# A change to a kernel

A Trainium2 kernel in raw Bass. Each change is traced through the code before it is run; then its result is given, and at the end why.

## The inputs

From the reference program:

~~~python
kernel_name = 'mk_cond_seq_d2_seqx_r8_6b625c'
~~~

The reference program's inputs, by name, type and shape:

~~~text
x: float32 [16, 128, 144]
cond_1152: float32 [16, 144]
L0_cond_Wq: float32 [144, 144]
L0_cond_Wk: float32 [144, 144]
L0_cond_Wv: float32 [144, 144]
L0_cond_Wp: float32 [144, 144]
L0_cond_bp: float32 [144]
L0_cond_W1: float32 [144, 576]
L0_cond_b1: float32 [576]
L0_cond_W2: float32 [576, 144]
L0_cond_b2: float32 [144]
L0_cond_Wa: float32 [144, 864]
L0_cond_ba: float32 [864]
L1_cond_W_qkv: float32 [144, 432]
L1_cond_b_qkv: float32 [432]
L1_cond_W_proj: float32 [144, 144]
L1_cond_b_proj: float32 [144]
L1_cond_W_fc1: float32 [144, 576]
L1_cond_b_fc1: float32 [576]
L1_cond_W_fc2: float32 [576, 144]
L1_cond_b_fc2: float32 [144]
L1_cond_W_ada: float32 [144, 864]
L1_cond_b_ada: float32 [864]
~~~

## The kernel

This version passes the check below. Parts that the changes do not touch are left out, as marked.

~~~python
from contextlib import ExitStack
import concourse.bass as bass
from concourse import mybir
F32 = mybir.dt.float32
F16 = mybir.dt.float16
BF16 = mybir.dt.bfloat16
ALU = mybir.AluOpType
ACT = mybir.ActivationFunctionType
AX_X = mybir.AxisListType.X
B, T, D = 16, 128, 144
H = 16
HD = D // H
FF = 4 * D
EPS = 1e-6
PAIRS = B // 4
TOK = 2 * T
NJ, NG = 4, 4
SLOT = 128 // NJ
# ... lines 19 to 24 stand in the diff
QK, VC = 2 * NG * 128, D
WCOLS = QK + VC + FF
WS = 16.0
HALF = D // 2
FCH = (FF + 127) // 128
# ... lines 30 to 37 stand in the diff
    return pair * per_pair + k
def wait(eng, sem, value):
    if not (isinstance(value, int) and value <= 0):
        eng.wait_ge(sem, value)
def two_layer_kernel(nc, x, c_rep, w_cat, w_proj, w_fc2, w_ada, wmask, qkmask, batch_sel, out):
    ctx = ExitStack()
    with ctx:
        def sb(name, shape, dt):
            return ctx.enter_context(nc.sbuf_tensor(name, shape, dt))
        def sem(name):
            return ctx.enter_context(nc.semaphore(name))
# ... lines 49 to 51 left out
        ident16 = sb("ident16", [128, 128], F16)
        identb = sb("identb", [128, 128], BF16)
        causal = sb("causal", [128, NG, 128], BF16)
# ... lines 55 to 57 left out
        qkmask_sb = sb("qkmask_sb", [128, 2], F32)
        c_sb = sb("c_sb", [HALF + 1, 2, MREP], F32)
        sc_sb = sb("sc_sb", [HALF + 1, 2, MREP], F32)
        w_raw = sb("w_raw", [KR, CH, WCOLS], F32)
        w_t = sb("w_t", [KR, WCOLS], F16)
        w16 = [sb(f"w16_{l}", [KR, CH, WCOLS], F16) for l in range(2)]
        wp_sb = [sb(f"wp_sb{l}", [HALF + 1, 2, D], F32) for l in range(2)]
        w2_sb = [sb(f"w2_sb{l}", [128, FCH, D], F32) for l in range(2)]
        wa_sb = [sb(f"wa_sb{l}", [HALF + 1, 2, MOD], F32) for l in range(2)]
# ... lines 67 to 69 left out
        x_in = [sb(f"x_in{l}", [128, 2, D], F32) for l in range(2)]
        x_mid = [sb(f"x_mid{l}", [128, 2, D], F32) for l in range(2)]
        x_next = [sb(f"x_next{l}", [128, 2, D], F32) for l in range(2)]
        x_fin = [sb(f"x_fin{l}", [128, 2, D], F32) for l in range(2)]
        gated = [sb(f"gated{l}", [128, 2, D], F32) for l in range(2)]
# ... lines 75 to 80 left out
        ln_t = [sb(f"ln_t{l}", [128, 2, D], F32) for l in range(2)]
        ln_h = [sb(f"ln_h{l}", [128, 2, D], F32) for l in range(2)]
        h_cat = [sb(f"h_cat{l}", [128, 2, CAT], F16) for l in range(2)]
        hT = [sb(f"hT{l}", [KR, CH, TOK], F16) for l in range(2)]
        v_aug = [sb(f"v_aug{l}", [128, 2, H, HD + 1], F32) for l in range(2)]
        qk_lo = [sb(f"qk_lo{l}", [128, 4, 2 * TOK], F16) for l in range(2)]
        qkT = [sb(f"qkT{l}", [128, 2 * NG, TOK], F16) for l in range(2)]
# ... lines 88 to 94 stand in the diff
        onT = [sb(f"onT{l}", [HALF + 1, 2, 2, 128], F32) for l in range(2)]
        ffT = [sb(f"ffT{l}", [128, FCH, TOK], F32) for l in range(2)]
        ps = [ctx.enter_context(nc.psum_tensor(f"ps{l}", [128, 4, 512], F32)) for l in range(2)]
        const_in, sel_in, c_in = sem("const_in"), sem("sel_in"), sem("c_in")
        wraw_in = per_layer(sem, "wraw_in")
        wa_in, wp_in = per_layer(sem, "wa_in"), per_layer(sem, "wp_in")
# ... lines 101 to 108 left out
        mod_ps = per_layer(sem, "mod_ps")
# ... lines 110 to 116 left out
        hi_done = per_layer(sem, "hi_done")
        hcat_ok = per_layer(sem, "hcat_ok")
        hT_ps = per_layer(sem, "hT_ps")
        hT_sb = per_layer(sem, "hT_sb")
        v_ps, v_sb = per_layer(sem, "v_ps"), per_layer(sem, "v_sb")
        qk_ps = per_layer(sem, "qk_ps")
        qk_hi = per_layer(sem, "qk_hi")
        qk_ok = per_layer(sem, "qk_ok")
        s_ps = per_layer(sem, "s_ps")
        mx_ok = per_layer(sem, "mx_ok")
        mneg_ok = per_layer(sem, "mneg_ok")
        mT_ps, mT_sb = per_layer(sem, "mT_ps"), per_layer(sem, "mT_sb")
        m_moved = [[sem(f"m_moved{l}{b}") for b in range(2)] for l in range(2)]
        st_ps = per_layer(sem, "st_ps")
        exp_ok = per_layer(sem, "exp_ok")
        cut_begun = per_layer(sem, "cut_begun")
        cut_ok = per_layer(sem, "cut_ok")
        av_ps = per_layer(sem, "av_ps")
        o_sb = per_layer(sem, "o_sb")
        on_ps = per_layer(sem, "on_ps")
        rden_ok = per_layer(sem, "rden_ok")
        on_ok = per_layer(sem, "on_ok")
        onT_ps, onT_sb = per_layer(sem, "onT_ps"), per_layer(sem, "onT_sb")
        pj_ps = per_layer(sem, "pj_ps")
        gated_ok = per_layer(sem, "gated_ok")
        xmid_ok = per_layer(sem, "xmid_ok")
        f_ps, f_sb = per_layer(sem, "f_ps"), per_layer(sem, "f_sb")
# ... lines 144 to 166 stand in the diff
            sp.dma_start(wmask_sb[:, :], wmask).then_inc(const_in, 16)
            sp.dma_start(qkmask_sb[:, :], qkmask).then_inc(const_in, 16)
            sp.dma_start(selc[:, :], batch_sel).then_inc(sel_in, 16)
            for st in range(2):
                sp.sem_inc(y_stored[st], 16)
            for l in range(2):
                sp.dma_start(wa_sb[l][:, :, :], w_ada[l]).then_inc(wa_in[l], 16)
                if l == 1:
                    sp.wait_ge(w_ok[0], CH)
# ... lines 176 to 188 stand in the diff
            turns(sp, step)
            for st in range(2):
                sp.wait_ge(y_stored[st], at(PAIRS, 16, 16))
        @block.gpsimd
        def _(pool):
            nc.gpsimd.memset(ident[:, :], 0.0).then_inc(zeroed, 1)
            nc.gpsimd.memset(causal[:, :, :], 0.0).then_inc(zeroed, 1)
            nc.gpsimd.memset(minus_half[:, :], -0.5).then_inc(zeroed, 1)
            nc.gpsimd.memset(eps_sb[:, :], EPS).then_inc(zeroed, 1)
            pool.wait_ge(zeroed, 4)
            nc.gpsimd.affine_select(out=ident[:, :], in_=ident[:, :], compare_op=ALU.not_equal, fill=1.0,
# ... lines 200 to 224 stand in the diff
        def _(act):
            act.wait_ge(c_in, 16)
            act.wait_ge(ones_ok, 1)
            nc.scalar.activation(sc_sb[0:HALF, :, :], c_sb[0:HALF, :, :], ACT.Silu).then_inc(silu_ok, 1)
            act.wait_ge(ident_ok, 2)
            nc.scalar.copy(ident16[:, :], ident[:, :]).then_inc(consts_ok, 1)
            nc.scalar.copy(identb[:, :], ident[:, :]).then_inc(consts_ok, 1)
            act.wait_ge(const_in, 32)
            for l in range(2):
                act.wait_ge(ada_ps[l], 1)
                nc.scalar.copy(mod_f[l][:, :].rearrange("p (a n) -> p a n", a=2),
                               ps[l][0:MREP, 0:2, 0:MOD // 2]).then_inc(ada_sb[l], 1)
                act.wait_ge(wraw_in[l], 16)
                for k in range(CH):
                    if CH * l + k > 0:
# ... lines 240 to 248 stand in the diff
                        wait(act, f_ps[st], at(turn, 3, 0))
                    else:
                        act.wait_ge(qk_ps[st], at(turn, 4, 4))
                        act.wait_ge(v_ps[st], at(turn, 1, 1))
# ... lines 253 to 309 stand in the diff
            nc.vector.memset(sc_sb[:, :, :], 1.0).then_inc(ones_ok, 1)
            for l in range(2):
                nc.vector.memset(h_cat[l][:, :, 3 * D:CAT], 1.0).then_inc(ones_ok, 1)
                nc.vector.memset(v_aug[l][:, :, :, HD], 1.0).then_inc(ones_ok, 1)
                nc.vector.memset(o_nat[l][:, :, :, HALF], 1.0).then_inc(ones_ok, 1)
                nc.vector.memset(ffT[l][64:128, FCH - 1, :], 1.0).then_inc(ones_ok, 1)
# ... lines 316 to 318 left out
            def modulation(l):
                f, r, p = mod_f[l], mod_r, mod_b[l]
                if l == 1:
                    dve.wait_ge(mod_ok[0], 1)
                dve.wait_ge(ada_sb[l], 1)
                scales = f[:, :].rearrange("p (a s n) -> p a s n", a=2, s=3)[:, :, 1, :]
                nc.vector.tensor_scalar(scales, scales, 1.0, None, ALU.add).then_inc(ada_one[l], 1)
                dve.wait_ge(ada_one[l], 1)
                nc.vector.tensor_copy(p[:, :], f[:, :]).then_inc(ada_split[l], 1)
                dve.wait_ge(ada_split[l], 1)
                for q in (32, 64):
                    nc.vector.tensor_tensor(r[q:q + 32, :], f[q:q + 32, :], p[q:q + 32, :],
                                            ALU.subtract).then_inc(ada_split[l], 1)
                dve.wait_ge(ada_split[l], 3)
                for q in (32, 64):
                    nc.vector.tensor_copy(p[q:q + 32, :], r[q:q + 32, :]).then_inc(ada_split[l], 1)
                dve.wait_ge(ada_split[l], 5)
                nc.vector.tensor_tensor(f[64:96, :], r[64:96, :], p[64:96, :],
                                        ALU.subtract).then_inc(ada_split[l], 1)
                dve.wait_ge(ada_split[l], 6)
                nc.vector.tensor_copy(p[64:96, :], f[64:96, :]).then_inc(mod_ok[l], 1)
            for l in range(2):
                modulation(l)
                for k in range(CH):
# ... lines 343 to 349 stand in the diff
                dve.sem_inc(aggr_begun[st], 1)
                for b in range(2):
                    nc.vector.bn_aggr(out=mv[st][:, b, :], in_=stats[st][:, b, :]).then_inc(mv_done[st], 1)
                dve.wait_ge(mv_done[st], at(turn, 4, 2 * n + 2))
                dve.wait_ge(mod_ps[st], at(turn, 2, n + 1))
                for b in range(2):
# ... lines 356 to 372 stand in the diff
                nc.vector.tensor_copy(gated[st][:, :, :],
                                      ps[st][:, 1, 0:2 * D].rearrange("p (b d) -> p b d", b=2)).then_inc(gated_ok[st], 1)
                dve.wait_ge(gated_ok[st], at(turn, 4, 2 * n + 1))
                nc.vector.tensor_tensor(gated[st][:, :, :], ps[st][:, 0, 0:2 * D].rearrange("p (b d) -> p b d", b=2),
# ... lines 377 to 411 stand in the diff
                    dve.wait_ge(rden_ok[st], at(turn, 2, b + 1))
                    wait(dve, onT_ps[st], at(turn, 2, 0))
                    for c in range(2):
                        hs = slice(c * H // 2, (c + 1) * H // 2)
                        nc.vector.tensor_tensor(
# ... lines 417 to 428 stand in the diff
                    else:
                        dve.wait_ge(y_stored[st], at(it, 16, 16))
                        residual(st, turn, 1, x_mid[st], x_fin[st], xout_ok[st])
            turns(dve, step)
        @block.tensor
        def _(pe):
            pe.wait_ge(silu_ok, 1)
            for l in range(2):
                pe.wait_ge(wa_in[l], 16)
                for n in range(2):
                    for c in range(2):
                        last = nc.tensor.matmul(ps[l][0:MREP, n, 0:MOD // 2], sc_sb[:, c, :],
                                                wa_sb[l][:, c, n * MOD // 2:(n + 1) * MOD // 2],
                                                start=(c == 0), stop=(c == 1))
                last.then_inc(ada_ps[l], 1)
# ... lines 444 to 446 left out
            def modulation(layer, st, it, at_b, cols):
                for b in range(2):
                    n = cols.stop - cols.start
                    last = nc.tensor.matmul(at_b(b), sel[:, bass.ds(first_row(st, it) + b, 1), :].rearrange("p a t -> p (a t)"),
                                            mod_b[layer][:, cols], start=True, stop=True)
                return last
            def transpose_h(st, bank):
                dst = ps[st][0:KR, bank, :].bitcast(F16).rearrange("p (c t) -> p c t", c=CH)
                for b in range(2):
                    for c in range(CH):
                        last = nc.tensor.transpose(dst[:, c, b * T:(b + 1) * T],
                                                   h_cat[st][:, b, c * KR:(c + 1) * KR], ident16[:, :])
                return last
            def stacked(out, layer, st, cols):
                for c in range(CH):
                    last = nc.tensor.matmul(out, w16[layer][:, c, cols], hT[st][:, c, :], start=(c == 0), stop=(c == CH - 1))
                return last
            def q_and_k(layer, st, gp):
                for n in range(2):
                    g = 2 * gp + n
# ... lines 467 to 506 stand in the diff
            def by_query(st, b):
                for g in range(NG):
                    last = nc.tensor.transpose(ps[st][:, 3 - b, g * 128:(g + 1) * 128], oT[st][:, g, :], ident[:, :])
                last.then_inc(on_ps[st], 1)
            def by_channel(st, b):
                for c in range(2):
# ... lines 513 to 532 stand in the diff
                        for c in range(CH):
# ... lines 534 to 620 stand in the diff
                    for b in range(2):
                        for m in range(FCH):
                            rows = 128 if m < FCH - 1 else FLAST + 1
                            last = nc.tensor.matmul(ps[st][:, 0, b * D:(b + 1) * D], ffT[st][0:rows, m, b * T:(b + 1) * T],
                                                    w2_sb[layer][0:rows, m, :], start=(m == 0), stop=(m == FCH - 1))
                    last.then_inc(y_ps[st], 1)
            turns(pe, step)
def _layout(inputs):
    import numpy as np
    f = {k: np.asarray(v) for k, v in inputs.items()}
    def slots(w, third):
        w = w.reshape(-1, NG, NJ, HD)
        o = np.zeros((w.shape[0], NG, NJ, SLOT), w.dtype)
        for p in range(3):
            o[..., p * HD:(p + 1) * HD] = w
        o[..., MROW] = third
        return o.reshape(w.shape[0], -1)
    def cat(wq, wk, wv, w1, bq, bk, bv, b1):
# ... lines 639 to 641 left out
        rows = np.concatenate([w, w, w, hi, lo, np.zeros((CAT - 3 * D - 2, WCOLS), w.dtype)], axis=0)
        return np.ascontiguousarray(rows.reshape(CH, KR, WCOLS).transpose(1, 0, 2))
    def halves(w, bias):
        o = np.zeros((HALF + 1, 2, w.shape[1]), w.dtype)
        o[:HALF] = w.reshape(2, HALF, -1).transpose(1, 0, 2)
        o[HALF, 0] = bias
        return o
    def hidden(w, bias):
        o = np.zeros((FCH * 128, w.shape[1]), w.dtype)
        o[:FF] = w
        o[FF] = bias
        return np.ascontiguousarray(o.reshape(FCH, 128, -1).transpose(1, 0, 2))
    z = np.zeros(D, np.float32)
# ... lines 655 to 661 left out
    a["w_fc2_0"] = hidden(f["L0_cond_W2"], f["L0_cond_b2"])
    a["w_fc2_1"] = hidden(f["L1_cond_W_fc2"], f["L1_cond_b_fc2"])
# ... lines 664 to 666 left out
    c_rep = np.zeros((HALF + 1, 2, MREP), c.dtype)
    for p in range(3):
        c_rep[:HALF, :, 32 * p:32 * p + B] = c.T.reshape(2, HALF, B).transpose(1, 0, 2)
    a["c_rep"] = c_rep
    r = np.arange(CAT).reshape(CH, KR).T
    low = ((r >= D) & (r < 2 * D)) | (r == 3 * D + 1)
    a["wmask"] = np.ascontiguousarray(np.where(low, WS, 0.0).astype(np.float32))
    slot = np.arange(128) % SLOT
    q_low = (slot >= 2 * HD) & (slot < 3 * HD)
    k_low = (slot >= HD) & (slot < 2 * HD)
    a["qkmask"] = np.stack([np.where(q_low, 1 / WS, 0.0), np.where(k_low, 1 / WS, 0.0)], axis=1).astype(np.float32)
    a["batch_sel"] = (np.arange(MREP)[:, None] % 32 == np.arange(B)[None]).astype(np.float32)
    return a
def kernel(**inputs):
# ... lines 681 to 687 left out
    out = nc.dram_tensor("out_dram", (B, T, D), F32, kind="ExternalOutput").ap()
# ... lines 689 to 693 left out
~~~

## The check

Each version is built for the chip and then run in the instruction-level simulator with its race detector on. The run must end, and the outputs must be finite and agree with the reference within bounds. A version can fail by a data race, a semaphore race, a deadlock, NaN or inf, wrong values, a read of memory that it has not written, or a refusal by the build. The simulator fills memory that was never written with NaN and refuses most reads of bytes that still belong to an earlier tile.

## Change 1, to the kernel above

~~~diff
--- before.py
+++ after.py
@@ -19,6 +19,8 @@
 PARTS = 3 * HD
 MROW = PARTS
 MS = 64.0
+UNITS = 2 * NJ
+NPROB = 4
 CH = 4
 KR = 109
 CAT = CH * KR
@@ -30,8 +32,19 @@
 FLAST = FF - 128 * (FCH - 1)
 MOD = 6 * D
 MREP = 96
-STEPS = 19
-LAG = 9
+WAY = ([("norm_stats", 0, 0.0), ("norm_rows", 0, 2.0), ("norm_parts", 0, 3.0), ("turn_h", 0, 4.2), ("v", 0, 6.0)]
+       + [("qk", i, 7.0 + i) for i in range(4)]
+       + [("score", i, 11.5 + 0.65 * i) for i in range(8)]
+       + [("maxima", 0, 15.0), ("maxima", 1, 17.7)]
+       + [("weight", i, 18.5 + 0.7 * i) for i in range(8)]
+       + [("value", i, 20.5 + 0.7 * i) for i in range(8)]
+       + [("values_out", 0, 23.2), ("values_out", 1, 26.0)]
+       + [("by_query", 0, 24.5), ("by_channel", 0, 26.0), ("by_query", 1, 26.7), ("by_channel", 1, 28.2)]
+       + [("project", 0, 29.5), ("norm_stats", 1, 31.5), ("norm_rows", 1, 33.5), ("norm_parts", 1, 34.5)]
+       + [("turn_h", 1, 35.7)] + [("hidden", i, 37.5 + i) for i in range(3)]
+       + [("mlp_out", 0, 41.0)])
+SPAN = 45.0
+LAG = 22.5
 def first_row(stream, pair):
     return 2 * (PAIRS * stream + pair)
 def at(pair, per_pair, k):
@@ -88,7 +101,7 @@
         mx = [sb(f"mx{l}", [128, 2, NJ, NG], F32) for l in range(2)]
         mneg = [sb(f"mneg{l}", [128, 2, NG, NJ], F16) for l in range(2)]
         mrow = [[sb(f"mrow{l}{b}", [NJ, NG, 128], F16) for b in range(2)] for l in range(2)]
-        probs = [[sb(f"probs{l}{k}", [128, 2, NG, 128], F32) for k in range(2)] for l in range(2)]
+        probs = [sb(f"probs{l}", [128, NPROB, NG, 128], F32) for l in range(2)]
         oT = [sb(f"oT{l}", [128, NG, 128], F32) for l in range(2)]
         rden = [sb(f"rden{l}", [128, 2, H], F32) for l in range(2)]
         o_nat = [sb(f"o_nat{l}", [128, 2, 2, HALF + 1], F32) for l in range(2)]
@@ -144,23 +157,21 @@
         y_ps = per_layer(sem, "y_ps")
         xout_ok = per_layer(sem, "xout_ok")
         block = ctx.enter_context(nc.Block())
+        lead = [(t + l * SPAN, 0, l, name, k) for l in range(2) for name, k, t in WAY]
+        follow = [(t + LAG, 1, l, name, k) for t, _, l, name, k in lead]
+        within = sorted(lead + [e for e in follow if e[0] < 2 * SPAN])
+        over = sorted((t - 2 * SPAN, st, l, name, k) for t, st, l, name, k in follow if t >= 2 * SPAN)
         def turns(eng, step):
-            def go(s, st, it):
-                layer, k = s // STEPS, s % STEPS
-                step(k, layer, st, it, 2 * it + layer)
-            for s in range(2 * STEPS):
-                go(s, 0, 0)
-                if s >= LAG:
-                    go(s - LAG, 1, 0)
+            for _, st, l, name, k in within:
+                step(name, k, l, st, 0, l)
             with eng.Fori(1, PAIRS) as i:
-                for s in range(2 * STEPS):
-                    go(s, 0, i)
-                    if s < LAG:
-                        go(2 * STEPS - LAG + s, 1, i - 1)
+                for t, st, l, name, k in sorted(within + [(t, 2, l, name, k) for t, _, l, name, k in over]):
+                    if st == 2:
+                        step(name, k, l, 1, i - 1, 2 * (i - 1) + l)
                     else:
-                        go(s - LAG, 1, i)
-            for s in range(LAG):
-                go(2 * STEPS - LAG + s, 1, PAIRS - 1)
+                        step(name, k, l, st, i, 2 * i + l)
+            for _, st, l, name, k in over:
+                step(name, k, l, st, PAIRS - 1, 2 * (PAIRS - 1) + l)
         @block.sync
         def _(sp):
             sp.dma_start(c_sb[:, :, :], c_rep).then_inc(c_in, 16)
@@ -176,13 +187,13 @@
                 sp.dma_start(w_raw[:, :, :], w_cat[l]).then_inc(wraw_in[l], 16)
                 sp.dma_start(wp_sb[l][:, :, :], w_proj[l]).then_inc(wp_in[l], 16)
                 sp.dma_start(w2_sb[l][:, :, :], w_fc2[l]).then_inc(wp_in[l], 16)
-            def step(s, layer, st, it, turn):
-                if s in (7, 8):
-                    b = s - 7
+            def step(stage, k, layer, st, it, turn):
+                if stage == "maxima":
+                    b = k
                     sp.wait_ge(mT_sb[st], at(turn, 2, b + 1))
                     sp.dma_start(qkT[st][MROW:128:SLOT, 0:NG, b * T:(b + 1) * T],
                                  mrow[st][b][:, :, :]).then_inc(m_moved[st][b], 16)
-                if s == 18 and layer == 1:
+                if stage == "mlp_out" and layer == 1:
                     sp.wait_ge(xout_ok[st], at(turn, 1, 1))
                     sp.dma_start(out[bass.ds(first_row(st, it), 2), :, :].rearrange("b t d -> t b d"),
                                  x_fin[st][:, :, :]).then_inc(y_stored[st], 16)
@@ -200,25 +211,24 @@
                                     base=0, pattern=[[-1, 128]], channel_multiplier=1).then_inc(ident_ok, 1)
             nc.gpsimd.affine_select(out=causal[:, :, :], in_=causal[:, :, :], compare_op=ALU.is_ge, fill=-1e30,
                                     base=0, pattern=[[0, NG], [-1, 128]], channel_multiplier=1).then_inc(ident_ok, 1)
-            def step(s, layer, st, it, turn):
-                if s == 0 and layer == 0:
+            def step(stage, k, layer, st, it, turn):
+                if stage == "norm_stats" and k == 0 and layer == 0:
                     wait(pool, xmid_ok[st], at(turn, 1, -1))
                     pool.dma_start(x_in[st][:, :, :],
                                    x[bass.ds(first_row(st, it), 2), :, :].rearrange("b t d -> t b d")
                                    ).then_inc(x_loaded[st], 16)
-                if s in (0, 15):
-                    n = 0 if s == 0 else 1
+                if stage == "norm_stats":
+                    n = k
                     pool.wait_ge(mv_done[st], at(turn, 4, 2 * n + 2))
                     nc.gpsimd.tensor_tensor(veps[st][:, :], mv[st][:, :, 1], eps_sb[:, :], ALU.add).then_inc(veps_done[st], 1)
                     pool.wait_ge(veps_done[st], at(turn, 2, n + 1))
                     nc.gpsimd.tensor_tensor(rstd[st][:, :], veps[st][:, :], minus_half[:, :], ALU.pow).then_inc(rstd_done[st], 1)
-                if 8 <= s < 12 and layer == 0:
-                    u = s - 8
-                    pool.wait_ge(exp_ok[st], at(turn, 4, u + 1))
+                if stage == "weight" and layer == 0:
+                    pool.wait_ge(exp_ok[st], at(turn, UNITS, k + 1))
                     pool.sem_inc(cut_begun[st], 1)
-                    p = probs[st][u % 2][:, :, :, :].rearrange("k j g q -> k (j g) q")
+                    p = probs[st][:, k % NPROB, :, :]
                     nc.gpsimd.affine_select(out=p, in_=p, compare_op=ALU.is_ge, fill=0.0, base=0,
-                                            pattern=[[0, 2 * NG], [1, 128]],
+                                            pattern=[[0, NG], [1, 128]],
                                             channel_multiplier=-1).then_inc(cut_ok[st], 1)
             turns(pool, step)
         @block.scalar
@@ -240,9 +250,9 @@
                         act.wait_ge(w_ok[(CH * l + k - 1) // CH], (CH * l + k - 1) % CH + 1)
                     nc.scalar.activation(w_t[:, :], w_raw[:, k, :], ACT.Copy,
                                          scale=wmask_sb[:, k:k + 1]).then_inc(w_lo[l], 1)
-            def step(s, layer, st, it, turn):
-                if s in (1, 16):
-                    n = 0 if s == 1 else 1
+            def step(stage, k, layer, st, it, turn):
+                if stage == "turn_h":
+                    n = k
                     bank = 2 if n == 0 else 0
                     act.wait_ge(hT_ps[st], at(turn, 2, n + 1))
                     if n == 0:
@@ -253,57 +263,54 @@
                     nc.scalar.copy(hT[st][:, :, :],
                                    ps[st][0:KR, bank, :].bitcast(F16).rearrange("p (c t) -> p c t", c=CH)
                                    ).then_inc(hT_sb[st], 1)
-                if s == 2:
+                if stage == "v":
                     act.wait_ge(v_ps[st], at(turn, 1, 1))
-                    wait(act, av_ps[st], at(turn, 4, 0))
+                    wait(act, av_ps[st], at(turn, UNITS, 0))
                     nc.scalar.activation(v_aug[st][:, :, :, 0:HD],
                                          ps[st][:, 3, 0:2 * D].rearrange("p (b h d) -> p b h d", b=2, h=H),
                                          ACT.Copy, scale=1.0 / WS).then_inc(v_sb[st], 1)
-                if s in (2, 3):
-                    for gp in (0, 1) if s == 2 else (2, 3):
-                        act.wait_ge(qk_ps[st], at(turn, 4, gp + 1))
-                        wait(act, qk_ok[st], at(turn, 4, 0))
-                        nc.scalar.activation(qk_lo[st][:, gp, :], ps[st][:, gp, :], ACT.Copy,
-                                             scale=qkmask_sb[:, gp // 2:gp // 2 + 1]).then_inc(qk_hi[st], 1)
-                if s in (7, 8):
-                    b = s - 7
+                if stage == "qk":
+                    act.wait_ge(qk_ps[st], at(turn, 4, k + 1))
+                    wait(act, qk_ok[st], at(turn, 4, 0))
+                    nc.scalar.activation(qk_lo[st][:, k, :], ps[st][:, k, :], ACT.Copy,
+                                         scale=qkmask_sb[:, k // 2:k // 2 + 1]).then_inc(qk_hi[st], 1)
+                if stage == "maxima":
+                    b = k
                     act.wait_ge(mT_ps[st], at(turn, 2, b + 1))
                     wait(act, m_moved[st][b], at(turn, 16, 0))
                     nc.scalar.copy(mrow[st][b][:, :, :],
-                                   ps[st][0:NJ, 2 + b, 0:256].bitcast(F16).rearrange("p (g q) -> p g q", g=NG)
+                                   ps[st][0:NJ, 3 - b, 0:256].bitcast(F16).rearrange("p (g q) -> p g q", g=NG)
                                    ).then_inc(mT_sb[st], 1)
-                if 8 <= s < 12:
-                    u = s - 8
-                    act.wait_ge(st_ps[st], at(turn, 4, u + 1))
-                    wait(act, av_ps[st], at(turn, 4, max(u - 1, 0)))
-                    nc.scalar.activation(probs[st][u % 2][:, :, :, :],
-                                         ps[st][:, 0:2, :].rearrange("p j (g q) -> p j g q", g=NG),
+                if stage == "weight":
+                    act.wait_ge(st_ps[st], at(turn, UNITS, k + 1))
+                    wait(act, av_ps[st], at(turn, UNITS, k + 1 - NPROB))
+                    nc.scalar.activation(probs[st][:, k % NPROB, :, :],
+                                         ps[st][:, k % 2, :].rearrange("p (g q) -> p g q", g=NG),
                                          ACT.Exp, scale=float(HD) ** -0.5).then_inc(exp_ok[st], 1)
-                if s in (10, 12):
-                    b = 0 if s == 10 else 1
-                    act.wait_ge(av_ps[st], at(turn, 4, 2 * b + 2))
+                if stage == "values_out":
+                    b = k
+                    act.wait_ge(av_ps[st], at(turn, UNITS, NJ * (b + 1)))
                     wait(act, on_ps[st], at(turn, 2, b))
                     nc.scalar.copy(oT[st][:, :, :],
                                    ps[st][:, 2, :].rearrange("p (g q) -> p g q", g=NG)).then_inc(o_sb[st], 1)
-                if s in (12, 14):
-                    b = 0 if s == 12 else 1
+                if stage == "by_channel":
+                    b = k
                     act.wait_ge(onT_ps[st], at(turn, 2, b + 1))
                     wait(act, pj_ps[st], at(turn, 1, 0))
                     nc.scalar.copy(onT[st][:, b, :, :],
                                    ps[st][0:HALF + 1, 3 - b, 0:256].rearrange("p (c q) -> p c q", c=2)
                                    ).then_inc(onT_sb[st], 1)
-                if s == 17:
+                if stage == "hidden":
                     func = ACT.Silu if layer == 0 else ACT.Gelu_apprx_tanh
+                    act.wait_ge(f_ps[st], at(turn, 3, k + 1))
                     wait(act, y_ps[st], at(turn, 1, 0))
-                    for k in range(3):
-                        act.wait_ge(f_ps[st], at(turn, 3, k + 1))
-                        if k < 2:
-                            o = ffT[st][:, 2 * k:2 * k + 2, :]
-                            i = ps[st][:, 1 + k, :].rearrange("p (c t) -> p c t", c=2)
-                        else:
-                            o = ffT[st][0:FLAST, FCH - 1, :]
-                            i = ps[st][0:FLAST, 3, 0:TOK]
-                        nc.scalar.activation(o, i, func, scale=1.0 / WS).then_inc(f_sb[st], 1)
+                    if k < 2:
+                        o = ffT[st][:, 2 * k:2 * k + 2, :]
+                        i = ps[st][:, 1 + k, :].rearrange("p (c t) -> p c t", c=2)
+                    else:
+                        o = ffT[st][0:FLAST, FCH - 1, :]
+                        i = ps[st][0:FLAST, 3, 0:TOK]
+                    nc.scalar.activation(o, i, func, scale=1.0 / WS).then_inc(f_sb[st], 1)
             turns(act, step)
         @block.vector
         def _(dve):
@@ -343,7 +350,7 @@
                     dve.wait_ge(w_lo[l], k + 1)
                     nc.vector.scalar_tensor_tensor(out=w16[l][:, k, :], in0=w_raw[:, k, :], scalar=WS,
                                                    in1=w_t[:, :], op0=ALU.mult, op1=ALU.subtract).then_inc(w_ok[l], 1)
-            def layer_norm(st, turn, n, x_sb, mod_at):
+            def norm_stats(st, turn, n, x_sb, mod_at):
                 for b in range(2):
                     nc.vector.bn_stats(out=stats[st][:, b, :], in_=x_sb[:, b, :]).then_inc(st_done[st], 1)
                 dve.wait_ge(st_done[st], at(turn, 4, 2 * n + 2))
@@ -356,17 +363,19 @@
                     nc.vector.scalar_tensor_tensor(out=ln_t[st][:, b, :], in0=x_sb[:, b, :], scalar=mv[st][:, b, 0:1],
                                                    in1=mod_at(b)[:, D:2 * D], op0=ALU.subtract,
                                                    op1=ALU.mult).then_inc(t_done[st], 1)
+            def norm_rows(st, turn, n, mod_at):
                 dve.wait_ge(rstd_done[st], at(turn, 2, n + 1))
                 for b in range(2):
                     dve.wait_ge(t_done[st], at(turn, 4, 2 * n + b + 1))
                     nc.vector.scalar_tensor_tensor(out=ln_h[st][:, b, :], in0=ln_t[st][:, b, :],
                                                    scalar=rstd[st][:, b:b + 1], in1=mod_at(b)[:, 0:D],
                                                    op0=ALU.mult, op1=ALU.add).then_inc(h_done[st], 1)
+            def norm_parts(st, turn, n):
                 dve.wait_ge(h_done[st], at(turn, 4, 2 * n + 2))
                 wait(dve, hT_ps[st], at(turn, 2, n))
-                for k in range(2):
-                    nc.vector.tensor_copy(h_cat[st][:, :, k * D:(k + 1) * D], ln_h[st][:, :, :]).then_inc(hi_done[st], 1)
-                dve.wait_ge(hi_done[st], at(turn, 4, 2 * n + 2))
+                for p in range(2):
+                    nc.vector.tensor_copy(h_cat[st][:, :, p * D:(p + 1) * D], ln_h[st][:, :, :]).then_inc(hi_done[st], 1)
+                dve.wait_ge(hi_done[st], at(turn, 4, 2 * n + 1))
                 nc.vector.tensor_tensor(h_cat[st][:, :, 2 * D:3 * D], ln_h[st][:, :, :], h_cat[st][:, :, 0:D],
                                         ALU.subtract).then_inc(hcat_ok[st], 1)
             def residual(st, turn, n, x_sb, x_out, done):
@@ -377,35 +386,40 @@
                                         gated[st][:, :, :], ALU.mult).then_inc(gated_ok[st], 1)
                 dve.wait_ge(gated_ok[st], at(turn, 4, 2 * n + 2))
                 nc.vector.tensor_tensor(x_out[:, :, :], x_sb[:, :, :], gated[st][:, :, :], ALU.add).then_inc(done, 1)
-            def step(s, layer, st, it, turn):
-                if s == 0:
-                    if layer == 0:
+            def step(stage, k, layer, st, it, turn):
+                x_sb = ((x_in, x_next)[layer], x_mid)[k % 2][st]
+                first = 2 * k
+                if stage == "norm_stats":
+                    if k == 1:
+                        dve.wait_ge(xmid_ok[st], at(turn, 1, 1))
+                    elif layer == 0:
                         dve.wait_ge(x_loaded[st], at(it, 16, 16))
                     else:
                         dve.wait_ge(xout_ok[st], at(turn, 1, 0))
-                    layer_norm(st, turn, 0, (x_in, x_next)[layer][st], lambda b: ps[st][:, b, :])
-                if s in (2, 3):
-                    for gp in (0, 1) if s == 2 else (2, 3):
-                        dve.wait_ge(qk_hi[st], at(turn, 4, gp + 1))
-                        wait(dve, st_ps[st], at(turn, 4, 0))
-                        nc.vector.scalar_tensor_tensor(
-                            out=qkT[st][:, 2 * gp:2 * gp + 2, :].rearrange("p g t -> p (g t)"),
-                            in0=ps[st][:, gp, :], scalar=1.0 / WS, in1=qk_lo[st][:, gp, :],
-                            op0=ALU.mult, op1=ALU.subtract).then_inc(qk_ok[st], 1)
-                if 4 <= s < 8:
-                    u = s - 4
-                    b, half = u // 2, u % 2
-                    dve.wait_ge(s_ps[st], at(turn, 4, u + 1))
-                    nc.vector.tensor_reduce(mx[st][:, b, 2 * half:2 * half + 2, :],
-                                            ps[st][:, 0:2, :].rearrange("p j (g k) -> p j g k", g=NG),
+                    norm_stats(st, turn, k, x_sb, lambda b: ps[st][:, first + b, :])
+                if stage == "norm_rows":
+                    norm_rows(st, turn, k, lambda b: ps[st][:, first + b, :])
+                if stage == "norm_parts":
+                    norm_parts(st, turn, k)
+                if stage == "qk":
+                    dve.wait_ge(qk_hi[st], at(turn, 4, k + 1))
+                    wait(dve, st_ps[st], at(turn, UNITS, 0))
+                    nc.vector.scalar_tensor_tensor(
+                        out=qkT[st][:, 2 * k:2 * k + 2, :].rearrange("p g t -> p (g t)"),
+                        in0=ps[st][:, k, :], scalar=1.0 / WS, in1=qk_lo[st][:, k, :],
+                        op0=ALU.mult, op1=ALU.subtract).then_inc(qk_ok[st], 1)
+                if stage == "score":
+                    b, j = k // NJ, k % NJ
+                    dve.wait_ge(s_ps[st], at(turn, UNITS, k + 1))
+                    nc.vector.tensor_reduce(mx[st][:, b, j, :], ps[st][:, k % 4, :].rearrange("p (g k) -> p g k", g=NG),
                                             AX_X, ALU.max).then_inc(mx_ok[st], 1)
-                    if half == 1:
-                        dve.wait_ge(mx_ok[st], at(turn, 4, u + 1))
+                    if j == NJ - 1:
+                        dve.wait_ge(mx_ok[st], at(turn, UNITS, k + 1))
                         wait(dve, mT_ps[st], at(turn, 2, 0))
                         nc.vector.tensor_scalar(mneg[st][:, b, :, :], mx[st][:, b, :, :].rearrange("p j g -> p g j"),
                                                 -1.0 / MS, None, ALU.mult).then_inc(mneg_ok[st], 1)
-                if s in (11, 13):
-                    b = 0 if s == 11 else 1
+                if stage == "by_query":
+                    b = k
                     dve.wait_ge(on_ps[st], at(turn, 2, b + 1))
                     heads = ps[st][:, 3 - b, :].rearrange("p (h s) -> p h s", h=H)
                     nc.vector.reciprocal(out=rden[st][:, b, :], in_=heads[:, :, HD]).then_inc(rden_ok[st], 1)
@@ -417,12 +431,10 @@
                             o_nat[st][:, b, c, 0:HALF].rearrange("p (h d) -> p h d", d=HD), heads[:, hs, 0:HD],
                             rden[st][:, b, hs].unsqueeze(2).broadcast_to([128, H // 2, HD]),
                             ALU.mult).then_inc(on_ok[st], 1)
-                if s == 15:
+                if stage == "project":
                     dve.wait_ge(pj_ps[st], at(turn, 1, 1))
                     residual(st, turn, 0, (x_in, x_next)[layer][st], x_mid[st], xmid_ok[st])
-                    dve.wait_ge(xmid_ok[st], at(turn, 1, 1))
-                    layer_norm(st, turn, 1, x_mid[st], lambda b: ps[st][:, 2 + b, :])
-                if s == 18:
+                if stage == "mlp_out":
                     dve.wait_ge(y_ps[st], at(turn, 1, 1))
                     if layer == 0:
                         residual(st, turn, 1, x_mid[st], x_next[st], xout_ok[st])
@@ -467,40 +479,33 @@
                     last = stacked(ps[st][:, gp, n * TOK:(n + 1) * TOK], layer, st, slice(g * 128, (g + 1) * 128))
                 last.then_inc(qk_ps[st], 1)
             def scores(layer, st, u):
-                b, half = u // 2, u % 2
+                b, r = u // NJ, SLOT * (u % NJ)
                 ts = slice(b * T, (b + 1) * T)
                 if layer == 0:
-                    for jj in range(2):
-                        nc.tensor.matmul(ps[st][:, jj, :], identb[:, :], causal[:, :, :], start=True, stop=False,
-                                         skip_group_check=True)
+                    nc.tensor.matmul(ps[st][:, u % 4, :], identb[:, :], causal[:, :, :], start=True, stop=False,
+                                     skip_group_check=True)
                 for g in range(NG):
-                    for jj in range(2):
-                        r = SLOT * (2 * half + jj)
-                        last = nc.tensor.matmul(ps[st][:, jj, g * 128:(g + 1) * 128], qkT[st][r:r + PARTS, g, ts],
-                                                qkT[st][r:r + PARTS, NG + g, ts], start=(layer == 1), stop=True,
-                                                skip_group_check=True)
+                    last = nc.tensor.matmul(ps[st][:, u % 4, g * 128:(g + 1) * 128], qkT[st][r:r + PARTS, g, ts],
+                                            qkT[st][r:r + PARTS, NG + g, ts], start=(layer == 1), stop=True,
+                                            skip_group_check=True)
                 last.then_inc(s_ps[st], 1)
             def scores_by_key(st, u):
-                b, half = u // 2, u % 2
+                b, r = u // NJ, SLOT * (u % NJ)
                 ts = slice(b * T, (b + 1) * T)
                 for g in range(NG):
-                    for jj in range(2):
-                        r = SLOT * (2 * half + jj)
-                        last = nc.tensor.matmul(ps[st][:, jj, g * 128:(g + 1) * 128], qkT[st][r:r + PARTS + 1, NG + g, ts],
-                                                qkT[st][r:r + PARTS + 1, g, ts], start=True, stop=True,
-                                                skip_group_check=True)
+                    last = nc.tensor.matmul(ps[st][:, u % 2, g * 128:(g + 1) * 128],
+                                            qkT[st][r:r + PARTS + 1, NG + g, ts], qkT[st][r:r + PARTS + 1, g, ts],
+                                            start=True, stop=True, skip_group_check=True)
                 last.then_inc(st_ps[st], 1)
             def values(st, u):
-                b, half = u // 2, u % 2
+                b, j = u // NJ, u % NJ
                 for g in range(NG):
-                    for jj in range(2):
-                        j = 2 * half + jj
-                        last = nc.tensor.matmul(ps[st][SLOT * j:SLOT * j + HD + 1, 2, g * 128:(g + 1) * 128],
-                                                v_aug[st][:, b, NJ * g + j, :], probs[st][u % 2][:, jj, g, :],
-                                                start=True, stop=True, skip_group_check=True)
+                    last = nc.tensor.matmul(ps[st][SLOT * j:SLOT * j + HD + 1, 2, g * 128:(g + 1) * 128],
+                                            v_aug[st][:, b, NJ * g + j, :], probs[st][:, u % NPROB, g, :],
+                                            start=True, stop=True, skip_group_check=True)
                 last.then_inc(av_ps[st], 1)
             def maxima(st, b):
-                dst = ps[st][0:NJ, 2 + b, 0:256].bitcast(F16).rearrange("p (g q) -> p g q", g=NG)
+                dst = ps[st][0:NJ, 3 - b, 0:256].bitcast(F16).rearrange("p (g q) -> p g q", g=NG)
                 for g in range(NG):
                     last = nc.tensor.transpose(dst[:, g, :], mneg[st][:, b, g, :], ident16[:, :])
                 last.then_inc(mT_ps[st], 1)
@@ -513,20 +518,15 @@
                     last = nc.tensor.transpose(ps[st][0:HALF + 1, 3 - b, c * 128:(c + 1) * 128],
                                                o_nat[st][:, b, c, :], ident[:, :])
                 last.then_inc(onT_ps[st], 1)
-            def values_ready(layer, st, it, turn, u):
-                if layer == 0:
-                    pe.wait_ge(cut_ok[st], at(it, 4, u + 1))
-                else:
-                    pe.wait_ge(exp_ok[st], at(turn, 4, u + 1))
-            def step(s, layer, st, it, turn):
-                if s == 0:
+            def step(stage, k, layer, st, it, turn):
+                if stage == "norm_stats" and k == 0:
                     pe.wait_ge(mod_ok[layer], 1)
                     wait(pe, xout_ok[st], at(turn, 1, 0))
                     modulation(layer, st, it, lambda b: ps[st][:, b, 0:2 * D], slice(0, 2 * D)).then_inc(mod_ps[st], 1)
-                if s == 1:
-                    pe.wait_ge(hcat_ok[st], at(turn, 2, 1))
-                    transpose_h(st, 2).then_inc(hT_ps[st], 1)
-                if s == 2:
+                if stage == "turn_h":
+                    pe.wait_ge(hcat_ok[st], at(turn, 2, k + 1))
+                    transpose_h(st, 2 if k == 0 else 0).then_inc(hT_ps[st], 1)
+                if stage == "v":
                     pe.wait_ge(hT_sb[st], at(turn, 2, 1))
                     pe.wait_ge(w_ok[layer], CH)
                     for b in range(2):
@@ -534,87 +534,67 @@
                             last = nc.tensor.matmul(ps[st][:, 3, b * D:(b + 1) * D], hT[st][:, c, b * T:(b + 1) * T],
                                                     w16[layer][:, c, QK:QK + D], start=(c == 0), stop=(c == CH - 1))
                     last.then_inc(v_ps[st], 1)
-                    q_and_k(layer, st, 0)
-                    q_and_k(layer, st, 1)
-                if s == 3:
-                    q_and_k(layer, st, 2)
-                    pe.wait_ge(v_sb[st], at(turn, 1, 1))
-                    q_and_k(layer, st, 3)
-                if s == 4:
-                    pe.wait_ge(qk_ok[st], at(turn, 4, 4))
-                    scores(layer, st, 0)
-                if s == 5:
-                    pe.wait_ge(mx_ok[st], at(turn, 4, 1))
-                    scores(layer, st, 1)
-                if s == 6:
-                    pe.wait_ge(mx_ok[st], at(turn, 4, 2))
-                    scores(layer, st, 2)
-                    pe.wait_ge(mneg_ok[st], at(turn, 2, 1))
-                    maxima(st, 0)
-                if s == 7:
-                    pe.wait_ge(mx_ok[st], at(turn, 4, 3))
-                    scores(layer, st, 3)
-                if s == 8:
-                    pe.wait_ge(mneg_ok[st], at(turn, 2, 2))
-                    maxima(st, 1)
-                    pe.wait_ge(m_moved[st][0], at(turn, 16, 16))
-                    scores_by_key(st, 0)
-                if s == 9:
-                    pe.wait_ge(exp_ok[st], at(turn, 4, 1))
-                    scores_by_key(st, 1)
-                    values_ready(layer, st, it, turn, 0)
-                    pe.wait_ge(mT_sb[st], at(turn, 2, 1))
-                    values(st, 0)
-                if s == 10:
-                    pe.wait_ge(exp_ok[st], at(turn, 4, 2))
-                    pe.wait_ge(m_moved[st][1], at(turn, 16, 16))
-                    scores_by_key(st, 2)
-                    values_ready(layer, st, it, turn, 1)
-                    values(st, 1)
-                if s == 11:
-                    pe.wait_ge(exp_ok[st], at(turn, 4, 3))
-                    scores_by_key(st, 3)
-                    pe.wait_ge(o_sb[st], at(turn, 2, 1))
-                    pe.wait_ge(mT_sb[st], at(turn, 2, 2))
-                    by_query(st, 0)
-                    values_ready(layer, st, it, turn, 2)
-                    values(st, 2)
-                if s == 12:
-                    pe.wait_ge(on_ok[st], at(turn, 4, 2))
-                    by_channel(st, 0)
-                    values_ready(layer, st, it, turn, 3)
-                    values(st, 3)
-                if s == 13:
-                    pe.wait_ge(o_sb[st], at(turn, 2, 2))
-                    by_query(st, 1)
-                    pe.wait_ge(exp_ok[st], at(turn, 4, 4))
+                if stage == "qk":
+                    if k == 3:
+                        pe.wait_ge(v_sb[st], at(turn, 1, 1))
+                    q_and_k(layer, st, k)
+                if stage == "score":
+                    if k == 0:
+                        pe.wait_ge(qk_ok[st], at(turn, 4, 4))
+                    if k >= 4:
+                        pe.wait_ge(mx_ok[st], at(turn, UNITS, k - 3))
+                    if k == 7:
+                        pe.wait_ge(mT_sb[st], at(turn, 2, 1))
+                    scores(layer, st, k)
+                if stage == "maxima":
+                    pe.wait_ge(mneg_ok[st], at(turn, 2, k + 1))
+                    maxima(st, k)
+                if stage == "weight":
+                    if k == 0:
+                        pe.wait_ge(mx_ok[st], at(turn, UNITS, 6))
+                    if k >= 2:
+                        pe.wait_ge(exp_ok[st], at(turn, UNITS, k - 1))
+                    pe.wait_ge(m_moved[st][k // NJ], at(turn, 16, 16))
+                    scores_by_key(st, k)
+                if stage == "value":
+                    if layer == 0:
+                        pe.wait_ge(cut_ok[st], at(it, UNITS, k + 1))
+                    else:
+                        pe.wait_ge(exp_ok[st], at(turn, UNITS, k + 1))
+                    if k == 0:
+                        pe.wait_ge(mT_sb[st], at(turn, 2, 2))
+                    if k == NJ:
+                        pe.wait_ge(o_sb[st], at(turn, 2, 1))
+                    values(st, k)
+                if stage == "by_query":
+                    pe.wait_ge(o_sb[st], at(turn, 2, k + 1))
+                    by_query(st, k)
+                if stage == "by_channel":
+                    pe.wait_ge(on_ok[st], at(turn, 4, 2 * k + 2))
+                    by_channel(st, k)
+                if stage == "project":
+                    pe.wait_ge(exp_ok[st], at(turn, UNITS, UNITS))
                     modulation(layer, st, it, lambda b: ps[st][:, 1, b * D:(b + 1) * D], slice(2 * D, 3 * D))
-                if s == 14:
-                    pe.wait_ge(on_ok[st], at(turn, 4, 4))
-                    by_channel(st, 1)
-                if s == 15:
                     pe.wait_ge(onT_sb[st], at(turn, 2, 2))
                     pe.wait_ge(wp_in[layer], 32)
                     for b in range(2):
                         for c in range(2):
-                            k = HALF + 1 - c
-                            last = nc.tensor.matmul(ps[st][:, 0, b * D:(b + 1) * D], onT[st][0:k, b, c, :],
-                                                    wp_sb[layer][0:k, c, :], start=(c == 0), stop=(c == 1))
+                            rows = HALF + 1 - c
+                            last = nc.tensor.matmul(ps[st][:, 0, b * D:(b + 1) * D], onT[st][0:rows, b, c, :],
+                                                    wp_sb[layer][0:rows, c, :], start=(c == 0), stop=(c == 1))
                     last.then_inc(pj_ps[st], 1)
-                    modulation(layer, st, it, lambda b: ps[st][:, 2 + b, 0:2 * D], slice(3 * D, 5 * D)).then_inc(mod_ps[st], 1)
-                if s == 16:
-                    pe.wait_ge(hcat_ok[st], at(turn, 2, 2))
-                    transpose_h(st, 0).then_inc(hT_ps[st], 1)
-                if s == 17:
-                    pe.wait_ge(hT_sb[st], at(turn, 2, 2))
-                    for m in range(FCH):
+                    modulation(layer, st, it, lambda b: ps[st][:, 2 + b, 0:2 * D],
+                               slice(3 * D, 5 * D)).then_inc(mod_ps[st], 1)
+                if stage == "hidden":
+                    if k == 0:
+                        pe.wait_ge(hT_sb[st], at(turn, 2, 2))
+                    for m in range(2 * k, min(2 * k + 2, FCH)):
                         rows = 128 if m < FCH - 1 else FLAST
                         w0 = QK + D + 128 * m
-                        last = stacked(ps[st][0:rows, 1 + m // 2, (m % 2) * TOK:(m % 2 + 1) * TOK], layer, st,
+                        last = stacked(ps[st][0:rows, 1 + k, (m % 2) * TOK:(m % 2 + 1) * TOK], layer, st,
                                        slice(w0, w0 + rows))
-                        if m % 2 == 1 or m == FCH - 1:
-                            last.then_inc(f_ps[st], 1)
-                if s == 18:
+                    last.then_inc(f_ps[st], 1)
+                if stage == "mlp_out":
                     pe.wait_ge(f_sb[st], at(turn, 3, 1))
                     modulation(layer, st, it, lambda b: ps[st][:, 1, b * D:(b + 1) * D], slice(5 * D, 6 * D))
                     pe.wait_ge(f_sb[st], at(turn, 3, 3))
~~~

### Trace

1. Hunks, in order.
- Constants: UNITS=8, NPROB=4; WAY, SPAN=45, LAG=22.5 replace STEPS.
- probs: one [128,4,NG,128] F32 per stream.
- turns: sorted event lists, one set for all engines.
- sync: steps keyed by "maxima" and "mlp_out".
- pool: norm_stats, and causal cuts per unit (8).
- act: qk per k; maxima reads bank 3-b; exp per unit from bank k%2; hidden per k.
- dve: layer_norm split in three; hi_done wait 2n+2 becomes 2n+1; one bank per reduce.
- pe: scores bank u%4, scores_by_key bank u%2, values per j, maxima bank 3-b, waits rewritten.

2. Does each stream keep its stage order across the loop? A layer ends at 41.0, below SPAN. Stream 1 entries past 90 are layer 1 with t>22.5: the first is value 3 (22.6), and weight 5 (22.0) stays within. In trip i they run at t-22.5, at most 18.5, before stream 1's next start at 22.5, with it=i-1. The epilogue uses PAIRS-1. The tie at 26.0 goes to by_channel, then values_out, on all engines. Order is sound.

3. Can a wait need a later event? The order is score 5, maxima 0, score 6, 7, maxima 1, w0, w1, w2, value0, w3, v1, w4, v2, w5, v3, w6, values_out0, v4, w7, v5, by_query0, v6, v7, by_channel0, values_out1. PE score 7 waits mT_sb 1: act's maxima 0 is earlier. Act w4 waits av_ps 1 (value0 earlier), w7 waits av_ps 4 (value3 earlier). PE w7 waits exp_ok 6, from w5. PE v4 waits o_sb 1, from values_out0, which needs av_ps 4, from v3. values_out1 waits on_ps 1, from by_query0. by_channel0 needs only on_ok 2. No wait points forward, so no cycle.

4. Counts: mx_ok, s_ps, st_ps, exp_ok and av_ps each rise 8 per turn; cut_ok rises 8 per pair and is waited with `at(it, UNITS, k + 1)`. For turn 0, `k + 1 - NPROB` gives -3..0 for k=0..3, skipped by `wait`. Turn 1 gives 5..8: slot 0 was last read by value 4, the fifth increment. A middle trip, turn 4, k=0, gives 29, again unit 4 of turn 3. Turn 7 ends at 64. f_ps gets one increment per hidden k, with m = 0-1, 2-3, 4.

5. Banks in scores. Unit 0..3 use banks 0..3 and row tiles 0..3, so no two row tiles meet in one bank. At entry `pe.wait_ge(qk_ok[st], at(turn, 4, 4))` clears all four. Unit 4 waits mx_ok 1, unit 5 mx_ok 2, 6 and 7 likewise. Maxima 0 writes bank 3: score 3 was reduced there, and mneg_ok 1 follows DVE's wait on mx_ok 4. Act then reads bank 3, and score 7 waits mT_sb 1. Maxima 1 in bank 2 waits mneg_ok 2, behind all eight reductions.

6. Banks in weight. Unit 0 takes bank 0 (last score 4), unit 1 bank 1 (score 5); mx_ok 6 covers both. Unit 2 puts row tile 2 in bank 0, where unit 0 used row tile 0: could two row tiles collide there? `pe.wait_ge(exp_ok[st], at(turn, UNITS, k - 1))` waits for exp of unit 0, so that unit's matmuls have ended. Unit 7 waits exp_ok 6 for unit 5, same bank.

7. Banks in value. Value 0 waits mT_sb 2, so act has left bank 2. Four units write partitions 32j..32j+9; act copies all 128 partitions after av_ps 4. What is in rows 10..31 of each slot? Score 6 filled bank 2, with -1e30 in layer 0. These are written, finite bytes; the transpose against ident puts them only in their own columns, and DVE reads only slot columns 0..HD. Harmless.
Value 4 waits o_sb 1. by_query0 uses bank 3, last read in score 7's reduction and behind mneg_ok 2. by_query1 takes bank 2 after o_sb 2. by_channel waits on_ok 2 and 4 before overwriting what DVE read.

8. Project and MLP. Bank 1 modulation waits exp_ok 8, which also frees bank 0. Banks 2 and 3 follow onT_sb 2. DVE reads them with `first = 2 * k`, giving 2 and 3. turn_h 1 in bank 0 follows hcat_ok 2, after the residual. Hidden banks 1, 2, 3 were last read by DVE before hcat_ok 2. mlp_out waits f_sb 1 for bank 1 and f_sb 3; next turn's norm_stats waits xout_ok.

9. SBUF. qkT is rewritten after st_ps of the whole earlier turn, and those matmuls waited m_moved. The DMA writes row 27 of each slot; scores read 27 rows, 0..26, so they do not touch it. scores_by_key needs row 27 and waits `m_moved[st][k // NJ]`. probs slot: exp, cut in place, value, next exp, linked by exp_ok, cut_ok, av_ps. Its size stays 8192 bytes per stream and partition. The cut view is [128,4,128] with pattern [[0,4],[1,128]], matching. `x_sb` picks x_in or x_next for k=0 and x_mid for k=1; k=1 waits xmid_ok. mx[:, b, j, :] is [128,4], matching the reduction; mneg waits mx_ok 4 or 8.

10. The weakened wait. Copy p=0 fills h_cat 0:D (hi_done 2n+1), p=1 fills D:2D (2n+2). The subtraction reads only 0:D, so 2n+1 covers its input. Who orders p=1's write before the transposes? PE waits only hcat_ok, incremented by the subtraction, issued after p=1 on DVE. The Trainium skill's TensorE page calls the VectorE queue strict FIFO, and the VectorE page says the next op does not start until the pipe empties, though it adds that this is no visibility fence for a following read. Here the reader waits on a later op's completion, not merely on issue. That makes p=1 finished by then under in-order execution, but the skill does not state completion order in those words. A race report remains a small possibility. For n=1 the wait is 4·turn+3, met only by the third copy, since one engine makes the increments in order.
The later ln_h overwrite rests on the same order.

11. Lines between the hunks that are left out, such as the rest of the constant setup, are not judged; no printed use of STEPS or of the old two-tile probs remains.

12. Weighing: event order, counts and bank reuse all close. The riskiest new access is the PE transpose reading h_cat D:2D, held by `pe.wait_ge(hcat_ok[st], at(turn, 2, k + 1))` behind the in-order DVE stream. Should the change fail, a data race there is the likely form. The forecast is that it passes.

Verdict before the run: it passes the check (chance of passing: 83 in 100).

### Result

The version passed the check.

## Why change 1 passed

A near version deadlocked:

~~~text
DeadlockException: Deadlock detected!
simulate(): machine quiescent with 24 timeline(s) still parked — deadlock:
  Core 0: PE waits for ACT, ACT waits for PE.
  The program has branches, so an instruction said to be still to come may never run.
  Core 0: PE is stuck at I-2307 (Matmult, kernel.py:502): o_sb0 (Sem191) is 0 and must be >= 1. ACT I-479 (TensorCopy, kernel.py:293) would add 1, but comes 2 instructions after I-476, where ACT is stuck; 7 more instructions would add to it.
[cut]
~~~

From that version to this one:

~~~diff
--- before.py
+++ after.py
@@ -39,4 +39,5 @@
        + [("weight", i, 18.5 + 0.7 * i) for i in range(8)]
        + [("value", i, 20.5 + 0.7 * i) for i in range(8)]
+       + [("values_out", 0, 23.2), ("values_out", 1, 26.0)]
        + [("by_query", 0, 24.5), ("by_channel", 0, 26.0), ("by_query", 1, 26.7), ("by_channel", 1, 28.2)]
        + [("project", 0, 29.5), ("norm_stats", 1, 31.5), ("norm_rows", 1, 33.5), ("norm_parts", 1, 34.5)]
@@ -287,5 +288,5 @@
                                          ps[st][:, k % 2, :].rearrange("p (g q) -> p g q", g=NG),
                                          ACT.Exp, scale=float(HD) ** -0.5).then_inc(exp_ok[st], 1)
-                if stage == "by_query":
+                if stage == "values_out":
                     b = k
                     act.wait_ge(av_ps[st], at(turn, UNITS, NJ * (b + 1)))
~~~

The easiest place to break is bank 2, which holds the value outputs of both runs of four units in turn. PE's value 4 must not overwrite it before ACT copies out the first four units: `if k == NJ: pe.wait_ge(o_sb[st], at(turn, 2, 1))`.

Every engine walks the same sorted list, so a wait whose increment comes from an earlier event, or from an earlier link of the same event, cannot close a cycle; one whose increment comes from a later event can. Here `("values_out", 0, 23.2)` puts ACT's copy between value 3 (22.6), whose av_ps 4 it needs, and value 4 (23.3). It also precedes weight 7 (23.4).

The near version runs the copy under "by_query", at 24.5. PE then stops at value 4, and its weight 7 matmuls lie behind that stop. ACT reaches its own weight 7 first and waits for st_ps 8, which only those matmuls give.

The message shows PE at a Matmult with o_sb0 at 0 needing 1, and ACT stuck before the TensorCopy I-479 that would add it. ACT's wait is not named; weight 7's st_ps is the likely one. The rule comes from the code's one-list schedule and in-order engine streams, and the message confirms the cycle.

The trace in hindsight. The forecast was right. Step 3 decided it: it laid out the merged order and placed values_out0 between w6 and v4, with "PE v4 waits o_sb 1, from values_out0, which needs av_ps 4, from v3". Recomputed times agree: 22.6, 22.7, 23.2, 23.3, 23.4. The counts in steps 2, 4 and 9 also recompute: first late entry 22.6, waits 5 and 29, last total 64, 8192 bytes. 

The result settles step 10's doubt about a race report on h_cat's second copy in the checker only; behaviour on a chip was not run. Step 11 set aside left-out lines without leaning on them.

To carry over. When all engines follow one time-sorted stage list, place each cross-engine wait and its increment in that list. Check that the incrementing event sorts before the waiting one or is the same event, especially when a PSUM bank is copied out halfway through a run of units.
